# A change to a kernel

A Trainium2 kernel in raw Bass. Each change is traced through the code before it is run; then its result is given, and at the end why.

## The inputs

From the reference program:

~~~python
kernel_name = 'mk_gnn_preln_d1_gnn_r32_9c816e'
~~~

The reference program's inputs, by name, type and shape:

~~~text
x: float32 [3125, 128]
src: int32 [103125]
dst: int32 [103125]
edge_attr_16: float32 [103125, 16]
L0_gnn_W1: float32 [5, 256, 256]
L0_gnn_B1: float32 [5, 256]
L0_gnn_BNW: float32 [5, 256]
L0_gnn_BNB: float32 [5, 256]
L0_gnn_W2: float32 [5, 128, 256]
L0_gnn_B2: float32 [5, 128]
L0_gnn_EW: float32 [5, 128, 16]
L0_gnn_EB: float32 [5, 128]
~~~

## The kernel

This version passes the check below. Parts that the changes do not touch are left out, as marked.

~~~python
import concourse.bass as bass
from concourse import mybir
from contextlib import ExitStack
P = 128
N_NODES, D = 3125, 128
N_EDGES, EDGE_F = 103125, 16
HID = 2 * D
LAYERS = 5
EPS = 1e-5
# ... lines 10 to 16 stand in the diff
COLS = 25 * 7 * SC
STRIPS = COLS // SC
GROUPS = COLS // GW
CHUNKS = 7
CW = COLS // CHUNKS
CSTRIPS = CW // SC
T = 2
WIN = T * P
STEP = 8
AW = NODE_TILES * GW
SLOTS = 2
CNT_BANKS = 3
FIRSTS = -(-N_EDGES // WIN) - 1
LIN = (FIRSTS + 1) * WIN
PAIRS = LIN + WIN
FAR = 1 << 20
GB = 106
BLOCKS = -(-GROUPS // GB)
ROW_TILES = 33
RUN = 11
TILES = ROW_TILES * NODE_TILES
STEPS = -(-(-(-N_EDGES // P)) // RUN)
# ... lines 39 to 44 stand in the diff
BATCHES = PAD_TILES // BATCH
UNITS = -(-NODE_TILES // 4)
UW = 4 * P
TERMS = 6
SK = TERMS * REC
# ... lines 50 to 54 left out
F32, BF16, FP16, I32 = mybir.dt.float32, mybir.dt.bfloat16, mybir.dt.float16, mybir.dt.int32
AX = mybir.AxisListType
W1A, W2T, B1, BNW, BNB, B2 = 0, 256, 512, 514, 516, 518
WP_COLS = 646
W1B, EWB = 0, 256
MP_COLS = 256 + SK
PLUS1, S_A, S_B, M_A, M_B, EPSC, ZERO, STACK = 0, 1, 2, 3, 4, 5, 6, 8
C_COLS = STACK + SK
# ... lines 63 to 69 stand in the diff
        self.engine, self.sem, self.base, self.n = engine, sem, base, 0
    def then(self, ins):
        self.n += 1
        ins.then_inc(self.sem, 1)
        self.engine.wait_ge(self.sem, self.base + self.n)
def window_of(i, q):
    return P * (i // 3) + 43 * (i % 3) + 4 * q - 17
def last_step(c):
# ... lines 78 to 83 stand in the diff
        a, end = k * P, min((k + 1) * P, COLS)
        while a < end:
            b = min(end, (a // CW + 1) * CW)
            pieces.append((k, a, b))
            a = b
    return pieces
# ... lines 90 to 96 stand in the diff
        def sem(name):
            return whole.enter_context(nc.semaphore(name))
        def sb(ctx, name, shape, dt):
            return ctx.enter_context(nc.sbuf_tensor(name, shape, dt))
        banks = [whole.enter_context(nc.psum_tensor(f"bank{i}", [P, 512], F32)) for i in range(8)]
        adj_t = sb(whole, "adj", [P, NODE_TILES * COLS], BF16)
        adj = adj_t[:, :].rearrange("p (k c) -> p k c", k=NODE_TILES)
        hp_t = sb(whole, "h_pieces", [P, NODE_TILES * PIECES * D], FP16)
        hp = hp_t[:, :].rearrange("p (k s f) -> p k s f", k=NODE_TILES, s=PIECES)
        h1 = sb(whole, "h1", [P, 2, COLS], F32)
        agg0 = h1[:, 1, :]
        s6 = sb(whole, "edge_sums", [SK, COLS], BF16)
        cst = sb(whole, "const_rows", [P, C_COLS], F32)
        wp = sb(whole, "weights", [P, WP_COLS], F32)
        mp = h1[:, 0, COLS - MP_COLS:COLS]
        ident = sb(whole, "ident", [P, P], BF16)
        flag = sb(whole, "flag", [1, 1], I32)
# ... lines 114 to 116 left out
            return h1[:, 0, :].bitcast(BF16)[:, ds(c * (2 * CW), CW)]
        l_c = sem("consts_loaded")
        l_wp = sem("weights_loaded")
        l_mp = sem("edge_weights_loaded")
# ... lines 121 to 127 stand in the diff
            diag_b = sb(ctx, "diag_b", [SK, SK], BF16)
            thr = sb(ctx, "thr", [P, BLOCKS], F32)
            count1 = sb(ctx, "count_firsts", [P, BLOCKS], F32)
            count2 = sb(ctx, "count_in_row", [P, BLOCKS], F32)
# ... lines 132 to 140 stand in the diff
                def carve(n, dt=BF16):
                    a = cut[0]
                    cut[0] += n if dt == BF16 else 2 * n
                    assert cut[0] <= 2 * (COLS - MP_COLS)
# ... lines 145 to 148 left out
            lo_oh = carve(SLOTS * SG * T * P).rearrange("p (b x) -> p b x", b=SLOTS)
            a_oh = carve(SLOTS * SG * T * AW).rearrange("p (b x) -> p b x", b=SLOTS)
# ... lines 151 to 154 left out
            at = tail + CW + SLOTS * RUN * DW
# ... lines 156 to 158 left out
            words = adj_t[:, :].bitcast(I32).rearrange("p (k w) -> p k w", k=NODE_TILES)
            wordsf = adj_t[:, :].bitcast(F32).rearrange("p (k w) -> p k w", k=NODE_TILES)
            s0 = STAGE // 2
            def row_st(b):
                return words[0:GB, 3 * b, s0:s0 + WIN]
            def hi_st(b):
                return words[0:GB, 3 * b, s0 + WIN:s0 + 2 * WIN]
            def pair_st(b):
                return words[0:GB, 3 * b + 1, s0:s0 + 2 * WIN]
            def rel_st(b):
                return wordsf[0:GB, 3 * b + 2, s0:s0 + WIN]
            def lo_st(b):
                return adj[0:GB, 3 * b + 2, STAGE + 2 * WIN:STAGE + 3 * WIN]
            def a_st(b):
# ... lines 173 to 189 stand in the diff
            s_row = [sem(f"row{b}_loaded") for b in range(BLOCKS)]
            s_start = sem("starts_made")
            s_pair = [sem(f"pairs{b}_loaded") for b in range(BLOCKS)]
            s_chain = sem("dve_chain")
            s_key = sem("keys_made")
            s_tr = sem("keys_transposed")
            s_kout = sem("keys_out")
            s_iota = sem("iotas_made")
            s_ident0 = sem("ident_zeroed")
# ... lines 199 to 204 stand in the diff
            s_diag_m = sem("piece_matrices_made")
            s_oh = sem("onehots_made")
            s_cnt = sem("strip_counted")
            s_ev = sem("strip_evacuated")
# ... lines 209 to 214 left out
            s_s6 = sem("edge_sum_pieces")
            s_mv = sem("ln_moments")
            s_sd = sem("ln_deviation")
            s_sh = sem("ln_shift_made")
            s_y = sem("ln_normalised")
            s_hi = sem("ln_high_piece")
# ... lines 221 to 228 stand in the diff
                return adj[:, :, ds(u * SC, SC)].rearrange("p k (g m) -> p g k m", g=SG)
            def bank_view(b):
                return cnt_ps[b][:, 0:SG * AW].rearrange("p (g k m) -> p g k m", g=SG, m=GW)
            def equal(out, values, key, n, j):
# ... lines 233 to 241 left out
            def stack(w):
                return nc.tensor.matmul(stack_ps[0:SK, 0:w], cst[0:REC, STACK:STACK + SK], sums[:, 0:w],
                                        start=True, stop=True, skip_group_check=True)
            def take_off(diag, w):
                return nc.tensor.matmul(stack_ps[0:SK, 0:w], diag[:, :], piece[:, 0:w], start=False, stop=True,
                                        skip_group_check=True)
            def stacked_out(out, w):
                return nc.scalar.activation(out, stack_ps[0:SK, 0:w], ACT.Identity, bias=cst[0:SK, PLUS1:PLUS1 + 1])
            with nc.Block() as block:
# ... lines 251 to 256 stand in the diff
                        sp.dma_start(attr_i[:, a:b, :],
# ... lines 258 to 267 stand in the diff
                @block.gpsimd
                def _(pool):
                    nc.gpsimd.iota(thr[:, :], [[GW * GB, BLOCKS]], base=0, channel_multiplier=GW,
                                   allow_small_or_imprecise_dtypes=True).then_inc(s_thr, 1)
                    nc.gpsimd.memset(x_st[:, NODE_TILES - 1, :], 0.0).then_inc(s_zero, 1)
                    nc.gpsimd.memset(ident[:, :], 0.0).then_inc(s_ident0, 1)
                    nc.gpsimd.memset(ones[:, :], 1.0)
                    nc.gpsimd.iota(iota_a[:, :].rearrange("p (k m) -> p k m", m=GW), [[STEP, NODE_TILES], [1, GW]], base=0,
# ... lines 276 to 278 left out
                    nc.gpsimd.iota(iota_d, [[1, DW]], base=0, channel_multiplier=0,
                                   allow_small_or_imprecise_dtypes=True).then_inc(s_iota, 1)
# ... lines 281 to 283 left out
                    def rows(b):
                        pool.wait_ge(s_lidx, 1 if b == 0 else 2)
                        nc.gpsimd.indirect_dma_start(row_st(b), None, dst_lin.rearrange("(r w) -> r w", w=WIN),
                                                     bass.IndirectOffsetOnAxis(row_i[0:GB, b:b + 1], 0)
                                                     ).then_inc(s_row[b], 16)
                    def pairs(b):
                        pool.wait_ge(s_start, b + 1)
                        nc.gpsimd.indirect_dma_start(pair_st(b), None, pair_lin,
                                                     bass.IndirectOffsetOnAxis(start_i[0:GB, b:b + 1], 0)
                                                     ).then_inc(s_pair[b], 16)
                    def low_piece(i):
                        pool.wait_ge(s_hi, i + 1)
                        nc.gpsimd.tensor_tensor(units(hp, i)[:, :, 1, :], units(x_st, i), units(hp, i)[:, :, 0, :],
                                                ALU.subtract).then_inc(hp_done, 1)
                    def add_own(n):
                        k, a, b = PIECES_OWN[n]
# ... lines 300 to 309 stand in the diff
                    for b in range(1, BLOCKS):
                        pairs(b)
                    n = 0
                    for u in range(STRIPS):
                        if u >= NORM_AT + 4 and (u - NORM_AT) % 4 == 0 and (u - NORM_AT) // 4 <= UNITS:
                            low_piece((u - NORM_AT) // 4 - 1)
# ... lines 316 to 318 left out
                    assert n == len(PIECES_OWN)
                    pool.wait_ge(s_own, len(PIECES_OWN))
                @block.vector
                def _(dve):
                    V = nc.vector
                    steps = Steps(dve, s_chain)
                    def dst_one_hots(i):
                        if i >= SLOTS:
                            dve.wait_ge(s_step, i - 1)
                        k, t = i // 3, (i % 3) * RUN
                        V.tensor_tensor(dst_oh[:, i % SLOTS, :].rearrange("p (q w) -> p q w", q=RUN),
                                        iota_d.unsqueeze(1).to_broadcast([P, RUN, DW]),
                                        rel_d[:, k, t:t + RUN].unsqueeze(2).to_broadcast([P, RUN, DW]),
                                        ALU.is_equal).then_inc(s_doh, 1)
                    def starts(b):
                        dve.wait_ge(s_row[b], 16)
                        steps.then(V.tensor_scalar(rel_st(b), row_st(b), thr[0:GB, b:b + 1], None, ALU.is_lt, ALU.add,
                                                   accum_out=count2[0:GB, b:b + 1]))
                        V.scalar_tensor_tensor(start_i[0:GB, b:b + 1], count1[0:GB, b:b + 1], float(WIN),
                                               count2[0:GB, b:b + 1], ALU.mult, ALU.add).then_inc(s_start, 1)
                    def keys(b):
                        dve.wait_ge(s_pair[b], 16)
                        pair = pair_st(b).rearrange("p (e c) -> p e c", c=2)
                        V.tensor_scalar(hi_st(b), pair[:, :, 0], 7, 3, ALU.logical_shift_right, ALU.logical_shift_left)
                        steps.then(V.tensor_scalar(rel_st(b), pair[:, :, 1], thr[0:GB, b:b + 1], -1.0, ALU.subtract, ALU.max))
# ... lines 344 to 349 stand in the diff
                                               accum_out=count1[0:GB, 0:1]))
                    V.tensor_copy(row_i[0:GB, 0:1], count1[0:GB, 0:1]).then_inc(s_lidx, 1)
                    for b in range(1, BLOCKS):
                        last = V.tensor_scalar(less_st(b), first_i[0:GB, :], thr[0:GB, b:b + 1], None, ALU.is_lt, ALU.add,
# ... lines 354 to 377 stand in the diff
                            dve.wait_ge(s_cnt, u - SLOTS + 1)
                        equal(lo_oh[:, u % SLOTS, :], iota_lo, key_lo[:, SG * u:SG * u + SG].rearrange("p g j t -> p (g j) t"),
                              P, SG * T)
                        equal(a_oh[:, u % SLOTS, :], iota_a, key_a[:, SG * u:SG * u + SG].rearrange("p g j t -> p (g j) t"),
                              AW, SG * T).then_inc(s_oh, 1)
                        if u + LEAD < STEPS:
                            dst_one_hots(u + LEAD)
                        for b in range(1, BLOCKS):
                            if u == COUNT_AT + 2 * b:
# ... lines 387 to 415 stand in the diff
                        pe.wait_ge(s_key, 2 * b + 2)
                        if b >= 2:
                            pe.wait_ge(s_kout, 2 * b - 2)
                        bank = agg0_ps[b % 2]
                        for n, st in enumerate((lo_st(b), a_st(b))):
                            for j in range(T):
                                last = nc.tensor.matmul(bank[:, (n * T + j) * GB:(n * T + j + 1) * GB],
                                                        st[:, j * P:(j + 1) * P], ident[0:GB, 0:GB],
                                                        start=(n == 0 and j == 0), stop=True, skip_group_check=True)
                        last.then_inc(s_tr, 1)
                    def counts(u):
                        pe.wait_ge(s_oh, u + 1)
                        if u >= CNT_BANKS:
                            pe.wait_ge(s_ev, u - CNT_BANKS + 1)
                        lo, a = lo_oh[:, u % SLOTS, :], a_oh[:, u % SLOTS, :]
                        for g in range(SG):
                            for j in range(T):
                                n = g * T + j
                                last = nc.tensor.matmul(cnt_ps[u % CNT_BANKS][:, g * AW:(g + 1) * AW], lo[:, n * P:(n + 1) * P],
                                                        a[:, n * AW:(n + 1) * AW], start=(n == 0), stop=(j == T - 1),
                                                        skip_group_check=True)
                        last.then_inc(s_cnt, 1)
                    def attr_step(i):
# ... lines 439 to 460 left out
                        for c in range(CHUNKS):
                            if i == last_step(c):
# ... lines 463 to 465 left out
                    for i in range(LEAD):
                        attr_step(i)
                    for u in range(STRIPS):
                        for b in range(1, BLOCKS):
# ... lines 470 to 475 stand in the diff
                            if u == step_strip(last_step(c)) + 2:
# ... lines 477 to 482 stand in the diff
                                pe.wait_ge(s_pc, 2 * c + 1)
                                take_off(diag_a, CW).then_inc(s_stk, 1)
                            if u == step_strip(last_step(c)) + 6:
# ... lines 486 to 495 left out
                                last.then_inc(s_agg0, 1)
                    c = CHUNKS - 1
                    pe.wait_ge(s_own, len(PIECES_OWN))
# ... lines 499 to 508 stand in the diff
                    def keys_out(b):
                        act.wait_ge(s_tr, b + 1)
                        for n, out in enumerate((key_lo, key_a)):
                            src_ps = agg0_ps[b % 2][:, n * T * GB:(n + 1) * T * GB].rearrange("p (j g) -> p g j", j=T)
                            nc.scalar.activation(out[:, b * GB:(b + 1) * GB], src_ps.unsqueeze(3).to_broadcast([P, GB, T, 2]),
                                                 ACT.Copy).then_inc(s_kout, 1)
                    def normalise(k):
                        nc.scalar.activation(x_st[:, k, :], x_st[:, k, :], ACT.Relu, bias=ln_shift[:, k:k + 1],
                                             scale=ln_rstd[:, k:k + 1]).then_inc(s_y, 1)
                    def high_piece(i):
                        act.wait_ge(s_y, min(4 * i + 4, NODE_TILES))
                        nc.scalar.activation(units(hp, i)[:, :, 0, :], units(x_st, i), ACT.Copy).then_inc(s_hi, 1)
                    def chunk_out(c):
# ... lines 522 to 537 stand in the diff
                        for c in range(CHUNKS):
                            at = u - step_strip(last_step(c))
                            if at == 1:
                                act.wait_ge(s_att, c + 1)
                                if c >= 1:
                                    act.wait_ge(s_stk, 3 * c - 2)
                                nc.scalar.activation(sums, att_ps[c % 2][0:REC, 0:CW], ACT.Copy).then_inc(s_sums, 1)
                            if at == 3:
# ... lines 546 to 548 left out
                                stacked_out(piece, CW).then_inc(s_pc, 1)
                            if at == 5:
                                act.wait_ge(s_stk, 3 * c + 2)
                                stacked_out(piece, CW).then_inc(s_pc, 1)
# ... lines 553 to 562 stand in the diff
                                act.wait_ge(s_sh, 1)
                            normalise(k)
                        if k >= 4 and k % 4 == 0 and k // 4 <= UNITS:
                            high_piece(k // 4 - 1)
# ... lines 567 to 569 left out
                    for c, k in agg0_steps(STRIPS - 1):
# ... lines 571 to 573 left out
                    act.wait_ge(s_agg0_ev, CHUNKS)
# ... lines 575 to 604 left out
            with nc.If(general > 0):
                with nc.Block() as block:
                    @block.sync
                    def _(sp):
                        def load(t):
                            sp.dma_start(g_src, src[:, ds(t * BATCH, BATCH)]).then_inc(s_gw, 16)
                            sp.dma_start(g_d, dst[:, ds(t * BATCH, BATCH)]).then_inc(s_gw, 16)
                            sp.dma_start(g_attr, attr[:, ds(t * (BATCH * REC), BATCH * REC)]).then_inc(s_gw, 16)
                        with sp.Fori(0, STRIPS) as u:
                            load(0)
                            with sp.Fori(1, BATCHES) as t:
                                sp.wait_ge(s_gcnt, u * BATCHES + t)
                                load(t)
                            sp.wait_ge(s_grest, u + 1)
                            sp.dma_start(rest_dram.rearrange("p (k c) -> p k c", k=NODE_TILES)[:, :, ds(u * SC, SC)],
                                         rest.rearrange("p (k m) -> p k m", k=NODE_TILES)).then_inc(s_gst, 16)
                        sp.wait_ge(s_gst, 16 * STRIPS)
                        with sp.Fori(0, CHUNKS) as c:
                            with sp.Fori(0, NODE_TILES) as k:
                                sp.wait_ge(s_gfree, c * NODE_TILES + k + 1)
                                sp.dma_start(rest_view(0), rest_dram[:, ds(k * COLS + c * CW, CW)]).then_inc(s_gload, 16)
# ... lines 626 to 632 left out
                    def _(dve):
                        V = nc.vector
                        dve.wait_ge(s_gset, 1)
                        with dve.Fori(0, STRIPS) as u:
# ... lines 637 to 658 left out
                            V.tensor_scalar(g_first, g_first, float(SC), None, ALU.add).then_inc(s_gnext, 1)
# ... lines 660 to 668 left out
                    def _(pe):
# ... lines 670 to 682 left out
                        with pe.Fori(0, STRIPS) as u:
# ... lines 684 to 687 left out
                            stack(SC).then_inc(s_gstack, 1)
# ... lines 689 to 708 left out
                    def _(act):
                        with act.Fori(0, STRIPS) as u:
                            act.wait_ge(s_gcnt, (u + 1) * BATCHES)
                            nc.scalar.activation(out_view(u), bank_view(0), ACT.Copy)
                            nc.scalar.activation(sums[:, 0:SC], att_ps[0][0:REC, 0:SC], ACT.Copy).then_inc(s_gev, 1)
# ... lines 714 to 718 left out
                            stacked_out(s6[:, ds(u * SC, SC)], SC).then_inc(s_gs6, 1)
                        with act.Fori(0, CHUNKS) as c:
                            act.wait_ge(s_gagg, c + 1)
                            nc.scalar.activation(agg0[:, ds(c * CW, CW)], agg0_ps[0][:, 0:CW], ACT.Copy).then_inc(s_gagg_ev, 1)
        with ExitStack() as ctx:
# ... lines 724 to 728 left out
            ones = sb(ctx, "ones2", [P, P], F32)
            inv = sb(ctx, "inverse_scale", [P, 1], F32)
            stats = sb(ctx, "bn_stats", [P, 2, CHUNKS * 6], F32)
# ... lines 732 to 734 left out
            mean_b, sd, rstd, scale, shift, ms, ub = (small[:, a:a + 2] for a in range(8, 22, 2))
# ... lines 736 to 785 left out
            with nc.Block() as block:
                @block.sync
                def _(sp):
                    def load_layer(l):
                        sp.wait_ge(hp_done, (l + 1) * UNITS)
                        sp.dma_start(mp, mpack[ds(l, 1)].rearrange("a p c -> (a p) c")).then_inc(l_mp, 16)
                        sp.dma_start(wp[:, :], wpack[ds(l, 1)].rearrange("a p c -> (a p) c")).then_inc(l_wp, 16)
                        with sp.If(general > 0):
                            with sp.Fori(0, CHUNKS) as c:
                                with sp.Fori(0, NODE_TILES) as k:
                                    sp.wait_ge(rest_free, ((l - 1) * CHUNKS + c) * NODE_TILES + k + 1)
# ... lines 797 to 800 left out
                    sp.wait_ge(agg_done, (LAYERS - 1) * CHUNKS)
                    sp.dma_start(x_res[:, 0:NODE_TILES - 1, :],
                                 x[0:(NODE_TILES - 1) * P, :].rearrange("(k p) f -> p k f", p=P)).then_inc(l_x, 16)
                    sp.dma_start(x_res[0:LAST_ROWS, NODE_TILES - 1, :],
                                 x[(NODE_TILES - 1) * P:N_NODES, :]).then_inc(l_x, 16)
                    for u in range(UNITS):
                        sp.wait_ge(o_done, u + 1)
# ... lines 808 to 810 left out
                        else:
                            sp.dma_start(out[u * UW:N_NODES, :], aggT[0:LAST_ROWS, D:2 * D]).then_inc(o_st, 16)
                    sp.wait_ge(o_st, 16 * UNITS)
                @block.tensor
                def _(pe):
# ... lines 816 to 840 left out
                    def hidden(l, c, b):
# ... lines 842 to 844 left out
                        if not (isinstance(c, int) and c < 2):
                            pe.wait_ge(h1_ev, l * CHUNKS + c - 1)
# ... lines 847 to 849 left out
                        if later(l):
                            pe.wait_ge(agg_ev, (l - 1) * CHUNKS + c + 1)
# ... lines 852 to 910 left out
                def _(act):
                    def evac_agg(l, c, b):
                        n = (l - 1) * CHUNKS + c
                        act.wait_ge(agg_done, n + 1)
                        if not (isinstance(c, int) and c == 0):
                            act.wait_ge(w1_done, (l * CHUNKS + c) * 2)
                        nc.scalar.activation(aggT[:, 0:CW], agg_ps[b][:, 0:CW], ACT.Copy).then_inc(agg_ev, 1)
                    def evac_h1(l, c, b):
                        for h in range(2):
                            if isinstance(c, int) and c == CHUNKS - 1 and h == 1:
                                act.wait_ge(st_last, l + 1)
                            else:
                                act.wait_ge(st_done, l * (2 * CHUNKS - 1) + 2 * c + h + 1)
                            last = nc.scalar.activation(h1[:, h, ds(c * CW, CW)], w1_ps[b][h][:, 0:CW], ACT.Identity,
                                                        bias=wp[:, B1 + h:B1 + h + 1])
# ... lines 926 to 931 left out
                    def normalise(l, final):
                        act.wait_ge(mv_done, l + 1)
                        nc.scalar.activation(sd[:, :], mv[:, :, 1], ACT.Sqrt, bias=cst[:, EPSC:EPSC + 1]).then_inc(sd_done, 1)
# ... lines 935 to 958 left out
                def _(pool):
                    nc.gpsimd.memset(ones[:, :], 1.0).then_inc(ones_done, 1)
                @block.vector
                def _(dve):
# ... lines 963 to 965 left out
                    def weights(l, final):
# ... lines 967 to 970 left out
                        if later(l):
                            V.tensor_scalar(w1, w1, inv[:, 0:1], None, ALU.mult).then_inc(w1_scaled, 1)
                        else:
                            V.tensor_scalar(w1, w1, 1.0 / LN_SCALE, None, ALU.mult).then_inc(w1_scaled, 1)
# ... lines 975 to 988 left out
                        V.tensor_tensor(parts, parts, ub.unsqueeze(2).to_broadcast([P, 2, D]), ALU.mult).then_inc(uw_done, 1)
# ... lines 990 to 1005 left out
                    def scale_back(l, steps):
                        steps.then(V.tensor_scalar(row[:, 3, :], row[:, 2, :], 1.0 / TOP, None, ALU.mult))
                        steps.then(V.tensor_tensor(row[:, 1, :], row[:, 3, :], ident[:, :], ALU.mult))
                        V.tensor_reduce(inv[:, 0:1], row[:, 1, :], AX.X, ALU.add).then_inc(w2_scaled, 1)
                    def statistics(l, c, b, last=False):
                        cols = N_NODES - (CHUNKS - 1) * CW if last else CW
                        for h in range(2):
                            dve.wait_ge(w1_done, (l * CHUNKS + c) * 2 + h + 1)
                            V.bn_stats(stats[:, h, ds(c * 6, 6)], w1_ps[b][h][:, 0:cols]
                                       ).then_inc(st_last if last and h == 1 else st_done, 1)
                    def bn(l):
# ... lines 1017 to 1028 left out
                        V.tensor_tensor(shift, wp[:, BNB:BNB + 2], ms, ALU.subtract).then_inc(bn_ready, 1)
                        v = h1[:, 1, 0:UW]
                        dve.wait_ge(h1_ev, (l + 1) * CHUNKS)
# ... lines 1032 to 1035 left out
                    def add_bias(l, u):
                        k, r = tiles_of(u), rows_of(u)
                        dve.wait_ge(w2_done, l * UNITS + u + 1)
                        V.tensor_tensor(unit_view(0, u), w2_view(u),
                                        wp[0:r, B2:B2 + D].unsqueeze(1).to_broadcast([r, k, D]), ALU.add).then_inc(t_done, 1)
                    def low_piece(l, u):
                        dve.wait_ge(hi_done, l * UNITS + u + 1)
                        V.scalar_tensor_tensor(hp_view(u, 1), unit_view(0, u), 0.0, hp_view(u, 0), ALU.max,
                                               ALU.subtract).then_inc(hp_done, 1)
                    def residual(l, u):
                        k, r = tiles_of(u), rows_of(u)
                        dve.wait_ge(t_done, l * UNITS + u + 1)
                        V.tensor_tensor(unit_view(1, u), unit_view(0, u), x_res[0:r, 4 * u:4 * u + k, :],
                                        ALU.add).then_inc(o_done, 1)
# ... lines 1050 to 1069 left out
def kernel(x, src, dst, edge_attr_16, L0_gnn_W1, L0_gnn_B1, L0_gnn_BNW, L0_gnn_BNB, L0_gnn_W2, L0_gnn_B2,
# ... lines 1071 to 1074 left out
    def by_tile(a, fill, own=None):
        a = np.asarray(a)
        pad = np.full((PAD_TILES * P,) + a.shape[1:], fill, a.dtype)
        pad[:N_EDGES] = a
        if own is not None:
            pad[SELF_TILE * P:SELF_TILE * P + N_NODES] = own
        return np.ascontiguousarray(np.moveaxis(pad.reshape((PAD_TILES, P) + a.shape[1:]), 1, 0))
    rec = np.ones((N_EDGES, REC), np.float32)
    rec[:, 1:] = np.asarray(edge_attr_16)
    attr = by_tile(rec, 0).reshape(P, PAD_TILES * REC)
    pair = np.zeros((PAIRS, 2), np.int32)
    pair[:, 1] = FAR
# ... lines 1087 to 1092 stand in the diff
    wpack = np.zeros((LAYERS, P, WP_COLS), np.float32)
    wpack[:, :, W1A:W1A + HID] = w1[:, :, :D].transpose(0, 2, 1)
    wpack[:, :, W2T:W2T + HID] = w2.transpose(0, 2, 1).reshape(LAYERS, 2, P, D).transpose(0, 2, 1, 3).reshape(LAYERS, P, HID)
    for at, v in ((B1, L0_gnn_B1), (BNW, L0_gnn_BNW), (BNB, L0_gnn_BNB)):
        wpack[:, :, at:at + 2] = np.asarray(v).reshape(LAYERS, 2, P).transpose(0, 2, 1)
    wpack[:, :, B2:B2 + D] = np.asarray(L0_gnn_B2)[:, None, :]
    mpack = np.zeros((LAYERS, P, MP_COLS), np.float32)
    mpack[:, :, W1B:W1B + HID] = w1[:, :, D:].transpose(0, 2, 1)
    for t in range(TERMS):
        mpack[:, :, EWB + t * REC] = eb
        mpack[:, :, EWB + t * REC + 1:EWB + (t + 1) * REC] = ew
    consts = np.zeros((P, C_COLS), np.float32)
    for t, (s_piece, m_piece) in enumerate(((0, 0), (0, 1), (0, 2), (1, 0), (1, 1), (2, 0))):
        rows = slice(t * REC, (t + 1) * REC)
        consts[t * REC, PLUS1] = 1.0
        consts[rows, S_A] = -1.0 if s_piece >= 1 else 0.0
        consts[rows, S_B] = -1.0 if s_piece >= 2 else 0.0
        consts[rows, M_A] = -1.0 if m_piece >= 1 else 0.0
        consts[rows, M_B] = -1.0 if m_piece >= 2 else 0.0
# ... lines 1112 to 1118 stand in the diff
    nc = bacc.Bacc("TRN2", target_bir_lowering=False, num_devices=1)
    ins = [nc.dram_tensor(n, a.shape, mybir.dt.from_np(a.dtype), kind="ExternalInput").ap() for n, a in arrays.items()]
    out = nc.dram_tensor("out", (N_NODES, D), F32, kind="ExternalOutput").ap()
    def scratch(name, shape, dt):
        return nc.dram_tensor(name, shape, dt, kind="Internal").ap()
    gin_program(nc, *ins, out, scratch("rest_dram", (P, NODE_TILES * COLS), BF16))
    r = run_bass_kernel_spmd(nc, [arrays], core_ids=[0])
    return r.results[0]["out"]
~~~

## The check

Each version is built for the chip and then run in the instruction-level simulator with its race detector on. The run must end, and the outputs must be finite and agree with the reference within bounds. A version can fail by a data race, a semaphore race, a deadlock, NaN or inf, wrong values, a read of memory that it has not written, or a refusal by the build. The simulator fills memory that was never written with NaN and refuses most reads of bytes that still belong to an earlier tile. The race detector takes semaphore waits and drains, with what follows from them, as order. Queue order serves between TensorE's matmuls and transposes, except in the row-tile case below; on another engine it does not order a compute instruction's write after an earlier compute instruction's read, whatever the distance. It also counts as data races, when nothing orders them, two engines on one PSUM bank and 32-partition quadrant, reads included; two matmuls from different row tiles of one tiling mode into one bank and quadrant; and two Pool instructions in which different Q7 cores both read or both write the same 16 partitions, the cores being counted from each operand's start partition. A wait on an engine's compute instruction covers its earlier compute instructions. Most reads of SBUF or PSUM bytes last written under another tensor's name are refused, padding included.

## Change 1, to the kernel above

~~~diff
--- before.py
+++ after.py
@@ -10,7 +10,6 @@
 NODE_TILES = -(-N_NODES // P)
 LAST_ROWS = N_NODES - (NODE_TILES - 1) * P
 REC = 1 + EDGE_F
-EXACT = 256
 GW = 6
 SG = 3
 SC = SG * GW
@@ -39,6 +38,8 @@
 DW = 40
 LEAD = 2
 ATTR_PARTS = ((0, 2), (2, 6), (6, 12), (12, 18), (18, 25))
+DST_ROWS = (13, 12)
+ORDER = -(-N_EDGES // P)
 SELF_TILE = TILES
 BATCH = 5
 PAD_TILES = TILES + NODE_TILES
@@ -63,7 +64,7 @@
 ds = bass.ds
 STAGE, DST_AT, TAB_AT, X_AT, ATTR_AT = 616, 1640, 1706, 1772, 2028
 COUNT_AT, KEYS_AT, KEYS_OUT_AT = 0, 8, 9
-MOMENTS_AT, SD_AT, SHIFT_AT, NORM_AT = 18, 24, 26, 27
+CHECK_AT, SUMS_AT, SQUARES_AT, SHIFT_AT, NORM_AT = 18, 7, 20, 34, 36
 AGG0_AT, AGG0_SPAN = 74, 100
 class Steps:
     def __init__(self, engine, sem, base=0):
@@ -78,6 +79,8 @@
     return max(i for i in range(STEPS) if window_of(i, 0) < (c + 1) * CW)
 def step_strip(i):
     return max(i - LEAD, 0)
+def ln_tiles(u, at):
+    return range(2 * (u - at), min(2 * (u - at) + 2, NODE_TILES)) if at <= u else ()
 def diag_pieces():
     pieces = []
     for k in range(NODE_TILES):
@@ -90,7 +93,7 @@
 def agg0_steps(u):
     n = CHUNKS * NODE_TILES - NODE_TILES
     return [(j // NODE_TILES, j % NODE_TILES) for j in range(n) if AGG0_AT + j * AGG0_SPAN // n == u]
-def gin_program(nc, x, first, dst_lin, pair_lin, src, dst, attr, consts, wpack, mpack, out, rest_dram):
+def gin_program(nc, x, first, dst_lin, pair_lin, order, dst_win, src, dst, attr, consts, wpack, mpack, out, rest_dram):
     assert COLS % CHUNKS == 0 and CW % SC == 0 and CHUNKS % 2 == 1 and UNITS % 2 == 1
     assert SG * AW <= 512 and PAD_TILES % BATCH == 0 and TILES * P >= N_EDGES and STEPS * RUN <= TILES
     with ExitStack() as whole:
@@ -121,7 +124,10 @@
         hp_done = sem("h_pieces_done")
         with ExitStack() as ctx:
             key_a = sb(ctx, "key_a", [P, BLOCKS * GB, T, 2], BF16)
-            tot = sb(ctx, "counted", [P, STRIPS], F32)
+            off = sb(ctx, "last_column", [P, 1], F32)
+            at_least = sb(ctx, "not_negative", [P, 3 + BLOCKS], F32)
+            worst = sb(ctx, "worst", [P, 2], F32)
+            bad = sb(ctx, "bad", [P, 3], F32)
             iota_a = sb(ctx, "iota_a", [P, AW], BF16)
             iota_lo = sb(ctx, "iota_lo", [P, P], BF16)
             diag_a = sb(ctx, "diag_a", [SK, SK], BF16)
@@ -132,9 +138,6 @@
             row_i = sb(ctx, "row_index", [P, BLOCKS], I32)
             start_i = sb(ctx, "start_index", [P, BLOCKS], I32)
             ones = sb(ctx, "ones", [P, 1], F32)
-            totp = sb(ctx, "counted_by_row", [P, 1], F32)
-            deg_stat = sb(ctx, "degree_stats", [1, 8], F32)
-            missing = sb(ctx, "missing", [1, 1], F32)
             h1_words = h1[:, 0, :].bitcast(BF16)
             def carver():
                 cut = [0]
@@ -173,17 +176,20 @@
                 return adj[0:GB, 3 * b + 2, STAGE + 3 * WIN:STAGE + 4 * WIN]
             first_i = words[:, 3 * BLOCKS, s0:s0 + FIRSTS]
             def less_st(b):
-                return wordsf[0:GB, 3 * BLOCKS + 1 + b, s0:s0 + FIRSTS]
+                return wordsf[0:GB, 3 * b + 2, s0:s0 + FIRSTS]
             assert 4 * BLOCKS + 1 <= NODE_TILES and FIRSTS <= 2 * WIN and STAGE + 4 * WIN <= DST_AT
-            dst_st = words[:, :, DST_AT // 2:DST_AT // 2 + ROW_TILES]
+            def order_st(h):
+                return words[:, 22 + h, s0:s0 + ORDER // 2 + 1]
+            def dst_st(h):
+                return words[:, 3 * BLOCKS + 1 + h, s0:s0 + DST_ROWS[h] * ROW_TILES]
+            moved = wordsf[:, 24, s0:s0 + ORDER // 2]
+            squares = wordsf[:, 3 * BLOCKS + 1 + BLOCKS, s0:s0 + D]
             rel_d = wordsf[:, :, DST_AT // 2:DST_AT // 2 + ROW_TILES]
             tab = wordsf[:, :, TAB_AT // 2:TAB_AT // 2 + ROW_TILES]
             x_st = wordsf[:, :, X_AT // 2:X_AT // 2 + D]
             attr_i = wordsf[:, :, ATTR_AT // 2:ATTR_AT // 2 + ROW_TILES * REC]
-            ln_stats = wordsf[:, 4 * BLOCKS + 1, s0:s0 + 6 * NODE_TILES].rearrange("p (k s) -> p k s", s=6)
-            ln_mv = tab[:, :, 6:8]
-            ln_sd, ln_inv, ln_rstd, ln_shift = (tab[:, :, 8 + n] for n in range(4))
-            assert 4 * BLOCKS + 2 <= NODE_TILES
+            ln_sum, ln_minus, ln_sq, ln_sd, ln_inv, ln_rstd, ln_shift = (tab[:, :, n] for n in range(7))
+            assert 3 * BLOCKS + 2 + BLOCKS <= 22 and ORDER // 2 + 1 <= 2 * WIN
             s_first = sem("firsts_loaded")
             s_thr = sem("thresholds_made")
             s_lidx = sem("row_indices_made")
@@ -199,6 +205,13 @@
             s_ident = sem("ident_made")
             s_tab = sem("tile_firsts_made")
             s_dst = sem("dst_loaded")
+            s_order = sem("order_loaded")
+            s_chk0 = sem("checks_zeroed")
+            s_bad = sem("bad_counted")
+            s_all = sem("bad_summed")
+            s_flag = sem("flag_made")
+            s_sum = sem("ln_sums")
+            s_minus = sem("ln_minus_mean")
             s_attr = [sem(f"attr_rows{m}_loaded") for m in range(len(ATTR_PARTS))]
             s_x = sem("x_loaded")
             s_zero = sem("x_pad_zeroed")
@@ -221,8 +234,6 @@
             s_own = sem("own_edges_added")
             s_agg0 = sem("first_layer_chunk")
             s_agg0_ev = sem("first_layer_chunk_out")
-            s_tot = sem("counted_reduced")
-            s_all = sem("counted_summed")
             cnt_ps, att_ps, stack_ps, agg0_ps = banks[0:CNT_BANKS], banks[3:5], banks[5], banks[6:8]
             PIECES_OWN = diag_pieces()
             def out_view(u):
@@ -251,6 +262,13 @@
                 @block.sync
                 def _(sp):
                     sp.dma_start(first_i, first.partition_broadcast(P)).then_inc(s_first, 16)
+                    for h in range(2):
+                        sp.dma_start(order_st(h), order[:, h * (ORDER // 2):(h + 1) * (ORDER // 2) + 1]).then_inc(s_order, 16)
+                    at = 0
+                    for h in range(2):
+                        n = DST_ROWS[h] * ROW_TILES
+                        sp.dma_start(dst_st(h), dst_win[:, at:at + n]).then_inc(s_dst, 16)
+                        at += n
                     sp.dma_start(cst[:, :], consts).then_inc(l_c, 16)
                     def attr_rows(m):
                         a, b = ATTR_PARTS[m]
@@ -258,10 +276,15 @@
                                      attr[:, a * ROW_TILES * REC:b * ROW_TILES * REC].rearrange(
                                          "p (k x) -> p k x", k=b - a)).then_inc(s_attr[m], 16)
                     sp.wait_ge(s_row[0], 16)
-                    sp.dma_start(dst_st, dst[:, 0:TILES].rearrange("p (k t) -> p k t", k=NODE_TILES)).then_inc(s_dst, 16)
                     attr_rows(0)
                     sp.wait_ge(s_pair[0], 16)
-                    for m in range(1, len(ATTR_PARTS)):
+                    attr_rows(1)
+                    sp.wait_ge(s_zero, 1)
+                    sp.dma_start(x_st[:, 0:NODE_TILES - 1, :],
+                                 x[0:(NODE_TILES - 1) * P, :].rearrange("(k p) f -> p k f", p=P)).then_inc(s_x, 16)
+                    sp.dma_start(x_st[0:LAST_ROWS, NODE_TILES - 1, :],
+                                 x[(NODE_TILES - 1) * P:N_NODES, :]).then_inc(s_x, 16)
+                    for m in range(2, len(ATTR_PARTS)):
                         attr_rows(m)
                     sp.dma_start(wp[:, :], wpack[0]).then_inc(l_wp, 16)
                     sp.dma_start(mp, mpack[0]).then_inc(l_mp, 16)
@@ -300,10 +323,11 @@
                         pool.wait_ge(s_ev, -(-b // SC))
                         nc.gpsimd.tensor_tensor(adj[:, k, a:b], adj[:, k, a:b], ident[:, a - k * P:b - k * P],
                                                 ALU.add).then_inc(s_own, 1)
-                    rows(0)
                     nc.gpsimd.iota(tab.rearrange("p k (r q) -> p k r q", r=3), [[P, NODE_TILES], [43, 3], [4, RUN]],
                                    base=-17, channel_multiplier=0,
                                    allow_small_or_imprecise_dtypes=True).then_inc(s_tab, 1)
+                    nc.gpsimd.memset(at_least[:, :], 0.0).then_inc(s_chk0, 1)
+                    rows(0)
                     pairs(0)
                     for b in range(1, BLOCKS):
                         rows(b)
@@ -344,6 +368,7 @@
                         V.scalar_tensor_tensor(lo_st(b), hi_st(b), -float(P // STEP), pair[:, :, 0], ALU.mult,
                                                ALU.add).then_inc(s_key, 1)
                         V.scalar_tensor_tensor(a_st(b), rel_st(b), float(GW), hi_st(b), ALU.min, ALU.add).then_inc(s_key, 1)
+                        V.tensor_scalar(at_least[0:GB, 2 + b:3 + b], rel_st(b)[:, WIN - 1:WIN], -float(GW), None, ALU.add)
                     dve.wait_ge(s_first, 16)
                     dve.wait_ge(s_thr, 1)
                     steps.then(V.tensor_scalar(less_st(0), first_i[0:GB, :], thr[0:GB, 0:1], None, ALU.is_lt, ALU.add,
@@ -354,24 +379,33 @@
                                                accum_out=count1[0:GB, b:b + 1])
                     steps.then(last)
                     V.tensor_copy(row_i[0:GB, 1:BLOCKS], count1[0:GB, 1:BLOCKS]).then_inc(s_lidx, 1)
+                    dve.wait_ge(s_order, 32)
+                    dve.wait_ge(s_chk0, 1)
+                    for h in range(2):
+                        steps.then(V.tensor_tensor(moved, order_st(h)[:, 1:], order_st(h)[:, 0:ORDER // 2], ALU.subtract))
+                        steps.then(V.tensor_scalar(moved, moved, 0.0, None, ALU.add, ALU.min,
+                                                   accum_out=at_least[:, h:h + 1]))
+                    starts(0)
+                    dve.wait_ge(s_dst, 32)
+                    dve.wait_ge(s_tab, 1)
+                    at = 0
+                    for h in range(2):
+                        part = slice(at, at + DST_ROWS[h])
+                        last = V.tensor_tensor(rel_d[:, part, :], dst_st(h).rearrange("p (k t) -> p k t", t=ROW_TILES),
+                                               tab[:, part, :], ALU.subtract)
+                        at += DST_ROWS[h]
+                    steps.then(last)
+                    V.tensor_scalar(tab, rel_d, 0.0, None, ALU.add, ALU.max, accum_out=off[:, :])
+                    V.tensor_scalar(tab, rel_d, 0.0, None, ALU.add, ALU.min, accum_out=at_least[:, 2 + BLOCKS:3 + BLOCKS])
+                    keys(0)
+                    dve.wait_ge(s_iota, 1)
+                    for i in range(LEAD):
+                        dst_one_hots(i)
                     dve.wait_ge(l_c, 16)
                     dve.wait_ge(s_ident, 1)
                     V.tensor_scalar(diag_a[:, :], ident[0:SK, 0:SK], cst[0:SK, S_A:S_A + 1], None, ALU.mult)
                     V.tensor_scalar(diag_b[:, :], ident[0:SK, 0:SK], cst[0:SK, S_B:S_B + 1], None,
                                     ALU.mult).then_inc(s_diag_m, 1)
-                    starts(0)
-                    dve.wait_ge(s_x, 32)
-                    dve.wait_ge(s_zero, 1)
-                    for k in range(NODE_TILES):
-                        last = V.bn_stats(ln_stats[:, k, :], x_st[:, k, :])
-                    steps.then(last)
-                    keys(0)
-                    dve.wait_ge(s_dst, 16)
-                    dve.wait_ge(s_tab, 1)
-                    steps.then(V.tensor_tensor(rel_d, dst_st, tab, ALU.subtract))
-                    dve.wait_ge(s_iota, 1)
-                    for i in range(LEAD):
-                        dst_one_hots(i)
                     for u in range(STRIPS):
                         dve.wait_ge(s_kout, 2 * ((SG * u + SG - 1) // GB + 1))
                         if u >= SLOTS:
@@ -387,29 +421,19 @@
                                 starts(b)
                             if u == KEYS_AT + 2 * b:
                                 keys(b)
-                        if MOMENTS_AT <= u < MOMENTS_AT + 5:
-                            for k in range(5 * (u - MOMENTS_AT), 5 * (u - MOMENTS_AT) + 5):
-                                last = V.bn_aggr(ln_mv[:, k, :], ln_stats[:, k, :])
-                            if u == MOMENTS_AT + 4:
-                                last.then_inc(s_mv, 1)
+                        if u == CHECK_AT:
+                            V.tensor_reduce(worst[:, 0:1], at_least[:, :], AX.X, ALU.min)
+                            steps.then(V.tensor_scalar(bad[:, 1:2], off[:, :], float(DW), None, ALU.is_ge))
+                            steps.then(V.tensor_scalar(bad[:, 0:1], worst[:, 0:1], 0.0, None, ALU.is_lt))
+                            V.tensor_tensor(bad[:, 2:3], bad[:, 0:1], bad[:, 1:2], ALU.add).then_inc(s_bad, 1)
+                        if u == CHECK_AT + 4:
+                            dve.wait_ge(s_all, 1)
+                            V.tensor_scalar(flag[:, :], stack_ps[0:1, 0:1], 0.5, None, ALU.is_ge).then_inc(s_flag, 1)
                         if u == SHIFT_AT:
                             dve.wait_ge(s_sd, 1)
                             steps.then(V.reciprocal(ln_inv, ln_sd))
                             steps.then(V.tensor_scalar(ln_rstd, ln_inv, LN_SCALE, None, ALU.mult))
-                            V.scalar_tensor_tensor(ln_shift, ln_mv[:, :, 0], -1.0, ln_rstd, ALU.mult, ALU.mult
-                                                   ).then_inc(s_sh, 1)
-                    dve.wait_ge(s_ev, STRIPS)
-                    V.tensor_reduce(totp[:, :], tot[:, :], AX.X, ALU.add).then_inc(s_tot, 1)
-                    dve.wait_ge(s_s6, CHUNKS)
-                    V.tensor_reduce(deg_stat[:, 0:1], s6[0:1, :], AX.X, ALU.add)
-                    steps.then(V.tensor_reduce(deg_stat[:, 1:2], s6[0:1, :], AX.X, ALU.max))
-                    V.tensor_scalar(deg_stat[:, 2:3], deg_stat[:, 0:1], float(N_EDGES + COLS), None, ALU.not_equal)
-                    steps.then(V.tensor_scalar(deg_stat[:, 3:4], deg_stat[:, 1:2], float(EXACT), None, ALU.is_ge))
-                    dve.wait_ge(s_all, 1)
-                    V.tensor_scalar(deg_stat[:, 4:5], stack_ps[0:1, 0:1], float(N_EDGES), None, ALU.not_equal)
-                    steps.then(V.tensor_tensor(deg_stat[:, 5:6], deg_stat[:, 2:3], deg_stat[:, 3:4], ALU.add))
-                    steps.then(V.tensor_tensor(missing[:, :], deg_stat[:, 5:6], deg_stat[:, 4:5], ALU.add))
-                    steps.then(V.tensor_scalar(flag[:, :], missing[:, :], 0.5, None, ALU.is_ge))
+                            V.tensor_tensor(ln_shift, ln_minus, ln_rstd, ALU.mult).then_inc(s_sh, 1)
                 @block.tensor
                 def _(pe):
                     def transposes(b):
@@ -470,6 +494,10 @@
                             if u == KEYS_OUT_AT + 2 * b:
                                 transposes(b)
                         counts(u)
+                        if u == CHECK_AT + 2:
+                            pe.wait_ge(s_bad, 1)
+                            nc.tensor.matmul(stack_ps[0:1, 0:1], bad[:, 2:3], ones[:, :], start=True, stop=True,
+                                             skip_group_check=True).then_inc(s_all, 1)
                         if u + LEAD < STEPS:
                             attr_step(u + LEAD)
                         for c in range(CHUNKS):
@@ -477,6 +505,8 @@
                                 pe.wait_ge(s_sums, c + 1)
                                 if c >= 1:
                                     pe.wait_ge(s_s6, c)
+                                if step_strip(last_step(c)) + 2 > CHECK_AT + 2:
+                                    pe.wait_ge(s_flag, 1)
                                 stack(CW).then_inc(s_stk, 1)
                             if u == step_strip(last_step(c)) + 4:
                                 pe.wait_ge(s_diag_m, 1)
@@ -499,10 +529,6 @@
                     pe.wait_ge(s_agg0_ev, c - 1)
                     for k in range(NODE_TILES):
                         last = agg0_products(k, c, agg0_ps[c % 2], k == NODE_TILES - 1)
-                        if k == NODE_TILES // 2:
-                            pe.wait_ge(s_tot, 1)
-                            nc.tensor.matmul(stack_ps[0:1, 0:1], totp[:, :], ones[:, :], start=True, stop=True,
-                                             skip_group_check=True).then_inc(s_all, 1)
                     last.then_inc(s_agg0, 1)
                 @block.scalar
                 def _(act):
@@ -522,16 +548,10 @@
                         act.wait_ge(s_agg0, c + 1)
                         nc.scalar.activation(agg0[:, c * CW:(c + 1) * CW], agg0_ps[c % 2][:, 0:CW],
                                              ACT.Copy).then_inc(s_agg0_ev, 1)
-                    act.wait_ge(s_zero, 1)
-                    act.dma_start(x_st[:, 0:NODE_TILES - 1, :],
-                                  x[0:(NODE_TILES - 1) * P, :].rearrange("(k p) f -> p k f", p=P)).then_inc(s_x, 16)
-                    act.dma_start(x_st[0:LAST_ROWS, NODE_TILES - 1, :],
-                                  x[(NODE_TILES - 1) * P:N_NODES, :]).then_inc(s_x, 16)
                     keys_out(0)
                     for u in range(STRIPS):
                         act.wait_ge(s_cnt, u + 1)
-                        nc.scalar.activation(out_view(u), bank_view(u % CNT_BANKS), ACT.Copy,
-                                             accum_out=tot[:, u:u + 1]).then_inc(s_ev, 1)
+                        nc.scalar.activation(out_view(u), bank_view(u % CNT_BANKS), ACT.Copy).then_inc(s_ev, 1)
                         for b in range(1, BLOCKS):
                             if u == KEYS_OUT_AT + 2 * b:
                                 keys_out(b)
@@ -553,10 +573,23 @@
                             if at == 7:
                                 act.wait_ge(s_stk, 3 * c + 3)
                                 stacked_out(s6[:, c * CW:(c + 1) * CW], CW).then_inc(s_s6, 1)
-                        if u == SD_AT:
-                            act.wait_ge(s_mv, 1)
-                            nc.scalar.activation(ln_sd, ln_mv[:, :, 1], ACT.Sqrt, bias=cst[:, EPSC:EPSC + 1]
-                                                 ).then_inc(s_sd, 1)
+                        for k in ln_tiles(u, SUMS_AT):
+                            if k == 0:
+                                act.wait_ge(s_x, 32)
+                            nc.scalar.activation(squares, x_st[:, k, :], ACT.Copy, accum_out=ln_sum[:, k:k + 1]
+                                                 ).then_inc(s_sum, 1)
+                            if k == NODE_TILES - 1:
+                                act.wait_ge(s_sum, NODE_TILES)
+                                nc.scalar.activation(ln_minus, ln_sum, ACT.Copy, scale=-1.0 / D).then_inc(s_minus, 1)
+                        for k in ln_tiles(u, SQUARES_AT):
+                            if k == 0:
+                                act.wait_ge(s_minus, 1)
+                            nc.scalar.activation(squares, x_st[:, k, :], ACT.Square, bias=ln_minus[:, k:k + 1],
+                                                 accum_out=ln_sq[:, k:k + 1]).then_inc(s_mv, 1)
+                            if k == NODE_TILES - 1:
+                                act.wait_ge(s_mv, NODE_TILES)
+                                nc.scalar.activation(ln_sd, ln_sq, ACT.Sqrt, bias=cst[:, EPSC:EPSC + 1], scale=1.0 / D
+                                                     ).then_inc(s_sd, 1)
                         k = u - NORM_AT
                         if 0 <= k < NODE_TILES:
                             if k == 0:
@@ -1087,6 +1120,12 @@
     pair[:N_EDGES, 0] = np.asarray(src)
     pair[:N_EDGES, 1] = np.asarray(dst)
     dst_lin = np.ascontiguousarray(pair[:LIN, 1])
+    far = np.full(ORDER * P + 1, FAR, np.int32)
+    far[:N_EDGES] = np.asarray(dst)
+    order = np.stack([far[p * ORDER:(p + 1) * ORDER + 1] for p in range(P)])
+    tiles = np.array([window_of(t // RUN, t % RUN) + DW // 2 for t in range(TILES)], np.int32).repeat(P)
+    tiles[:N_EDGES] = np.asarray(dst)
+    dst_win = np.ascontiguousarray(tiles.reshape(TILES, P).T)
     first = np.ascontiguousarray(dst_lin[WIN::WIN].reshape(1, FIRSTS))
     w1, w2 = np.asarray(L0_gnn_W1), np.asarray(L0_gnn_W2)
     ew, eb = np.asarray(L0_gnn_EW), np.asarray(L0_gnn_EB)
@@ -1112,7 +1151,8 @@
         consts[0:REC, STACK + t * REC:STACK + (t + 1) * REC] = np.eye(REC)
     consts[:, EPSC] = EPS
     arrays = {
-        "x": np.ascontiguousarray(x), "first": first, "dst_lin": dst_lin, "pair": pair,
+        "x": np.ascontiguousarray(x), "first": first, "dst_lin": dst_lin, "pair": pair, "order": order,
+        "dst_win": dst_win,
         "src": by_tile(src, 0, np.arange(N_NODES)),
         "dst": by_tile(dst, -1, np.arange(N_NODES)), "attr": attr, "consts": consts, "wpack": wpack, "mpack": mpack,
     }
~~~

### Trace

1. Hunks in order.
- Constants: EXACT, MOMENTS_AT and SD_AT go; DST_ROWS, ORDER = 806, CHECK_AT = 18, SUMS_AT = 7 and SQUARES_AT = 20 arrive, with `ln_tiles`; SHIFT_AT becomes 34 and NORM_AT 36.
- Buffers: `tot`, `totp`, `deg_stat`, `missing` go; `off`, `at_least` [P,8], `worst`, `bad` arrive.
- Staging views in `adj`: `less_st` moves; `order_st`, `dst_st(h)`, `moved`, `squares` are added; the LayerNorm vectors become columns 0..6 of `tab`.
- Semaphores: seven new, `s_tot` gone, `s_all` redeclared.
- SP: loads of order and dst come right after `first_i`; x moves here from ACT.
- Pool: the `tab` iota moves ahead and `at_least` is zeroed.
- DVE: order, window and key checks; flag made at strip 22; bn_stats and the tail removed.
- PE: flag matmul at strip 20, `s_flag` wait before later stacks.
- ACT: LayerNorm sums and squares; no `accum_out` on strips.
- Host: `order` and `dst_win`.

2. Staging layout. COLS = 3150, so a `words` row has 1575 words; GROUPS = 525, BLOCKS = 5, s0 = 308, FIRSTS = 402. Key staging uses rows 0..14 and `first_i` row 15. `dst_st` uses rows 16 and 17 (429 and 396 words), `squares` row 21 (128), `order_st` rows 22 and 23 (404), `moved` row 24 (403). The furthest of those in rows 15 to 24 ends at word 737, below DST_AT/2 = 820. The asserts give 22 <= 22 and 404 <= 512. No overlap.

3. Does `less_st(b)` in row 3b+2 collide with `rel_st(b)`, `lo_st` or `a_st`? All are DVE writes. `steps.then` on the count instruction waits for `less_st(0)`, and `steps.then(last)` covers b = 1..4 before any `starts(b)`. Closed.

4. Order check. Halves are columns 0..403 and 403..806, each giving 403 differences. Each `moved` instruction is followed by a Steps wait, so both the read and the rewrite of `moved` are ordered. `s_order` reaches 32 from two loads, and the wait asks for 32. The Pool zeroing of `at_least` is met by `s_chk0`.

5. Window check. `window_of(t // RUN, t % RUN)` gives 128k + 43r + 4q - 17, the `tab` iota's value. Host padding gives rel 20, inside 0..39, and padded attributes are 0. `steps.then(last)` precedes both rewrites of `tab`, closing the write after read. The two `tensor_scalar` rewrites are adjacent writes of the same bytes on DVE with no wait between; nobody reads those values. The check's text denies queue order for a write after a read, and does not name this case. The VectorE page of the Trainium skill says the next op does not start until the pipe empties, while warning that this is no visibility fence. No stale read can follow. ACT later overwrites columns of `tab` at u = 7, after `s_cnt` 8, which follows `s_oh` and so DVE's rewrites.

6. Is `off` read before written? Its accumulator write precedes `s_oh` 1; at u = 18 DVE has waited `s_cnt` 17, which covers it. `at_least` column 7 is covered likewise.

7. Key checks: for b = 1..4 keys(b) runs at u = 8 + 2b, so keys(4) at u = 16, after that strip's one-hots. Its last instruction writes `at_least` column 6 with no increment. The reduce at u = 18 reads it. The wait `s_cnt` >= 18 - 2 + 1 = 17 covers only `s_oh` 17, issued before keys(4). `dst_one_hots(20)` waits `s_step` 19, tied to the one-hots issued at u = 16, also before it. `s_kout` asks only 2. So no semaphore covers this read. Six DVE instructions lie between: two one-hots and one dst one-hot at each of strips 17 and 18. The VectorE page measures the stale read between consecutive ops and says one intervening DVE op removes it; the check's "whatever the distance" is stated for a write after a read only. This stays the weakest place. Column 5, from u = 14, is covered.

8. Flag arithmetic: `steps.then` on the `bad[:, 1:2]` line covers the reduce into `worst`; the next waits for `bad[:, 0:1]`. PE waits `s_bad`. `ones` comes from a Pool memset ahead of `s_iota`, which DVE waited before `s_bad`.

9. Bank 5. last_step(0) = 10 gives strip 8: stack at 10, take-offs at 12 and 14, ACT's final read at 15. PE at u = 20 has waited `s_ev` 18 in counts(20), covering ACT's u = 15 read. last_step(1) = 21 gives strip 19: stack at 21, and 21 > 20 makes it wait `s_flag`. DVE reads the bank at u = 22 after `s_all`. So `start=True` clears no open group, and no two engines meet there.

10. Can that wait deadlock? PE stalls at u = 21 after counts(21) and attr_step(23). DVE at u = 22 needs `s_cnt` 21 and `s_step` 23, the latter from attr_step(22) issued at PE u = 20. Both exist. PE's `s_bad` wait at 20 needs DVE u = 18, which needs `s_cnt` 17. No cycle.

11. Loads. SP waits `s_row[0]`, `s_pair[0]` and `s_zero`, then loads x. The Pool and DVE prologue supplies these without x, so ACT's `s_x` 32 wait at u = 7 is met. The memset of the last x tile is ordered before the load by `s_zero`.

12. ACT LayerNorm. Sums run u = 7..19, squares u = 20..32; strip 33 ends at column 612, below 616, so ACT's strips do not touch `squares` meanwhile. `squares` is write-only, again repeated writes on one FIFO engine. `ln_minus` waits `s_sum` 25; the first Square waits `s_minus`; the Sqrt waits `s_mv` 25. That last wait also orders the reads of `x_st` before `normalise` writes it. Variance is ln_sq/128 plus eps; shift is -mean times the scaled rstd, as before. DVE waits `s_sd` at 34; ACT waits `s_sh` at 36.

13. Later overwrites: `normalise` ends at u = 60, the last high piece falls at 64, and `x_st` starts at strip 98. The first-layer products start at 74; their `hp_done` wait lies in lines left out, unchanged. `tab` starts at strip 94.

14. Removed waits on `s_ev`, `s_s6` and `s_tot` served only the deleted counts. Flag's reader is in omitted lines. The general path remains correct if flagged. SBUF shrinks by roughly 700 bytes.

15. Weighing: no certain fault appears. The riskiest access is the reduce of `at_least` at u = 18 against keys(4) at u = 16, unwaited but six DVE ops apart; the scratch rewrites come next. The separation by the strip 17 and 18 one-hots is what closes it, on the measured distance rule. The forecast is a pass, with a data race as the alternative.

Verdict before the run: it passes the check (chance of passing: 69 in 100).

### Result

The version failed with a data race.

~~~text
RaceCondition: Single-core race (core 0)
WRITE(adj) without proper synchronization with prior op WRITE(adj) which is DVE instruction #16, but this WRITE is only synchronized with DVE instructions through #15.
Prior Instruction I-234 : DVE TensorScalarPtr wait:S[dve_chain]>=8 out=[dt.float32@adj_set+853:[[39375, 128], [1575, 25], [1, 33]], dt.float32@last_column_set:[[1, 128], [1, 1]]] in=[dt.float32@adj_set+820:[[39375, 128], [1575, 25], [1, 33]], 0] op0=AluOpType.add reverse0=False op1=AluOpType.max reverse1=False apply_transpose=False is_tensor_scalar_addr=False is_scalar_tensor_tensor=False is_tensor_tensor_scan=False negate_second_output=False 
Current Instruction I-235 : DVE TensorScalarPtr out=[dt.float32@adj_set+853:[[39375, 128], [1575, 25], [1, 33]], dt.float32@not_negative_set+7:[[8, 128], [1, 1]]] in=[dt.float32@adj_set+820:[[39375, 128], [1575, 25], [1, 33]], 0] op0=AluOpType.add reverse0=False op1=AluOpType.min reverse1=False apply_transpose=False is_tensor_scalar_addr=False is_scalar_tensor_tensor=False is_tensor_tensor_scan=False negate_second_output=False 
~~~

## Trying a fix

I-234 and I-235 are the two DVE `tensor_scalar` checks that put their elementwise output in all 25 x 33 words of `tab` from +853. They differ in `accum_out`: `off` for I-234, column 7 of `at_least` for I-235. I-234 carries the wait `dve_chain` >= 8; I-235 carries none, so it is synchronized only through DVE #15, not #16. Step 5 saw the pair and dismissed it. A repair can order the second write after the first; a Steps wait does so. ACT's `squares` is rewritten unwaited for each tile, in both passes: `s_sum` and `s_mv` already count those writes. No wait covers the write of `at_least` column 6 in keys(4) before the reduce at strip 18, so a Steps wait is added there too.

~~~diff
--- before.py
+++ after.py
@@ -369,5 +369,6 @@
                                                ALU.add).then_inc(s_key, 1)
                         V.scalar_tensor_tensor(a_st(b), rel_st(b), float(GW), hi_st(b), ALU.min, ALU.add).then_inc(s_key, 1)
-                        V.tensor_scalar(at_least[0:GB, 2 + b:3 + b], rel_st(b)[:, WIN - 1:WIN], -float(GW), None, ALU.add)
+                        steps.then(V.tensor_scalar(at_least[0:GB, 2 + b:3 + b], rel_st(b)[:, WIN - 1:WIN], -float(GW), None,
+                                                   ALU.add))
                     dve.wait_ge(s_first, 16)
                     dve.wait_ge(s_thr, 1)
@@ -396,5 +397,5 @@
                         at += DST_ROWS[h]
                     steps.then(last)
-                    V.tensor_scalar(tab, rel_d, 0.0, None, ALU.add, ALU.max, accum_out=off[:, :])
+                    steps.then(V.tensor_scalar(tab, rel_d, 0.0, None, ALU.add, ALU.max, accum_out=off[:, :]))
                     V.tensor_scalar(tab, rel_d, 0.0, None, ALU.add, ALU.min, accum_out=at_least[:, 2 + BLOCKS:3 + BLOCKS])
                     keys(0)
@@ -577,4 +578,6 @@
                             if k == 0:
                                 act.wait_ge(s_x, 32)
+                            else:
+                                act.wait_ge(s_sum, k)
                             nc.scalar.activation(squares, x_st[:, k, :], ACT.Copy, accum_out=ln_sum[:, k:k + 1]
                                                  ).then_inc(s_sum, 1)
@@ -585,4 +588,6 @@
                             if k == 0:
                                 act.wait_ge(s_minus, 1)
+                            else:
+                                act.wait_ge(s_mv, k)
                             nc.scalar.activation(squares, x_st[:, k, :], ACT.Square, bias=ln_minus[:, k:k + 1],
                                                  accum_out=ln_sq[:, k:k + 1]).then_inc(s_mv, 1)
~~~

Each rewrite of `tab` or `squares` now follows a wait on the previous write, and every keys(b) ends in a waited write, so the reduce is ordered. Steps counts its own increments, and before tile k exactly k increments of `s_sum` or `s_mv` have been issued, so no new wait can block. Nothing new is allocated. The remaining risk is a fault in left-out lines or wrong values that the race hid; it weighs less than the closed accesses. Chance of passing: 85 in 100.

The patched version passed the check.

The run confirms the four waits together, not each alone, and the patched version was not run on a chip. Real waits cure the reported pair. "rewritten unwaited for each tile, in both passes" is too wide: the first `Square` already waited `s_minus`. DVE waits at the end of all five keys(b), where the read at strip 18 needed it only for keys(4).

## Why change 1 failed

The deciding rule comes from the check's statement: waits and drains, with what follows from them, give order, and among compute instructions queue order serves only between TensorE's matmuls and transposes, except in the row-tile case. The message applies that to a write after a write on DVE.

Before the change nothing rewrote the whole of `tab` after its iota: the one subtraction read it, and the moments had columns of their own.

For the reported pair only the checker objects. Both lines write `rel_d` plus 0.0, by the printed code nobody reads these `tab` values, and ACT overwrites columns 0..3 and DVE columns 4..6 only after `s_cnt`, which follows `s_oh` and so both writes.

The trace in hindsight. Step 5 went wrong. It found the pair, "adjacent writes of the same bytes on DVE with no wait between", then dropped it because nobody reads the values and the check "does not name this case". The check lists what counts as order and, among compute instructions, exempts only TensorE's matmuls and transposes, except in the row-tile case, so two DVE writes of the same bytes need a wait or an explicit drain between them. The `steps.then(last)` just above, which the trace credits with ordering the rewrites after the subtraction, does nothing between the rewrites.

Step 12 repeated the error: `squares` as "repeated writes on one FIFO engine" leaves consecutive ACT writes unordered. The patched version waits for the previous tile's `s_sum` or `s_mv`.

Step 7 correctly traced that no semaphore covers `at_least` column 6 at u = 18, and its count of six intervening instructions holds. It then leaned on distance, from a chip measurement, which is not an order the checker takes, though it still called this the weakest place. The patched version ends keys(b) in a Steps wait. Whether the failing version would also have been stopped at these two places was not run. Step 15 inherited the errors: it closed the read by distance and ranked the scratch rewrites behind it. Step 1 has a slip without effect on the failure: of the seven semaphore lines added, one redeclares `s_all`, so six semaphores are new, not seven.

To carry over. When a change adds consecutive DVE or ACT instructions that share a throwaway output, look for a wait or drain, direct or through other engines, that orders each write after the one before; under this check neither unread values, queue order on these engines nor a distance of several instructions stands in for one.
